# A change to a kernel

A Trainium2 kernel in raw Bass. Each change is traced through the code before it is run; then its result is given, and at the end why.

## The inputs

The reference program's inputs, by name, type and shape:

~~~text
x: float32 [64, 64, 128]
ctx_1024: float32 [64, 64, 128]
g_xattn: float32 [1]
g_ffn: float32 [1]
L0_xattn_ln1_g: float32 [128]
L0_xattn_ln1_b: float32 [128]
L0_xattn_ln2_g: float32 [128]
L0_xattn_ln2_b: float32 [128]
L0_xattn_Wq: float32 [128, 128]
L0_xattn_Wk: float32 [128, 128]
L0_xattn_Wv: float32 [128, 128]
L0_xattn_Wfc: float32 [128, 128]
L0_ffn_Wg: float32 [128, 8]
L0_ffn_Ws1: float32 [128, 256]
L0_ffn_Ws3: float32 [128, 256]
L0_ffn_Ws2: float32 [256, 128]
L0_ffn_We1: float32 [8, 128, 256]
L0_ffn_We3: float32 [8, 128, 256]
L0_ffn_We2: float32 [8, 256, 128]
~~~

## The kernel

This version passes the check below. Parts that the changes do not touch are left out, as marked.

~~~python
from contextlib import ExitStack
import concourse.bass as bass
from concourse import mybir
ALU = mybir.AluOpType
ACT = mybir.ActivationFunctionType
AX_X = mybir.AxisListType.X
F32 = mybir.dt.float32
F32R = mybir.dt.float32r
I32 = mybir.dt.int32
P = 128
EPS = 1e-5
def gated_attention_and_experts(nc, x, ctx_in, g_xattn, g_ffn, ln1_g, ln1_b, ln2_g, ln2_b,
                                wq, wk, wv, wfc, wg, ws1, ws3, ws2, we1, we3, we2, out, w_dram):
    B, L, D = x.shape
    E, _, F = we1.shape
    HEADS = 16
    HD = D // HEADS
    SCALE = float(HD) ** -0.5
    NT = B * L // P
    HG = HEADS // 4
# ... lines 21 to 24 left out
    NC = NT // CH
# ... lines 26 to 36 left out
    FULLS = 12
    HALVES = 7
    DYN = FULLS + HALVES
    SLOTS = E + DYN
    JMAX = T // ROWS
    STARTS = 2 * E + 1
    HIGHEST = E - 1
    TS = T + HALF
    XROWS = E * TS + ROWS
    XW = D + 2
    NOWHERE = 1000.0
    LARGEST = 1e38
    ZROWS = 8
    YROWS = 2 * T + SLOTS * ROWS
    XALL = -(-XROWS // (P * ZROWS)) * P * ZROWS
    WBUF = 4
    OWN = 3
    XT = 3
    YBUF = 4
    RING = 6
    XBUF = 4
    SHARED = NC
    AHEAD = 5
    EARLY = 3
    LB = 4
    MVS = 4 * LB
    UNITS = SHARED + SLOTS
# ... lines 64 to 71 stand in the diff
    assert B % 2 == 0 and L == 64 and D == P and WALL % WSL == 0 and T % ROWS == 0 and NT == 32
    assert (2 * T - E * (HALF + 1)) // ROWS + E <= DYN and (2 * T + E * (HALF - 1)) // HALF - E <= 2 * FULLS + HALVES
    xt = x.rearrange("(t b) l d -> (b l) t d", b=2)
    ct = ctx_in.rearrange("(t b) l d -> (b l) t d", b=2)
    ot = out.rearrange("(t b) l d -> (b l) t d", b=2)
    xs = nc.dram_tensor("expert_rows", (XALL, XW), F32).ap()
    ys = nc.dram_tensor("token_sums", (YROWS, D), F32).ap()
    with ExitStack() as stack:
        def sb(name, shape, dt=F32):
            return stack.enter_context(nc.sbuf_tensor(name, shape, dt))
        def sem(name):
            return stack.enter_context(nc.semaphore(name))
        x_sb = sb("x_sb", [P, NT, D])
        c_sb = sb("c_sb", [P, NT, XW])
        w_raw = sb("w_raw", [P, RING, WSL])
        w_hi = sb("w_hi", [P, WALL], F32R)
        w_lo = sb("w_lo", [P, WALL], F32R)
        xT_hi = sb("xT_hi", [P, NC, CT], F32R)
        xT_lo = sb("xT_lo", [P, NC, CT], F32R)
        wq_sb = sb("wq_sb", [P, D])
# ... lines 92 to 129 left out
        top1 = sb("top1", [P, NT])
        top2 = sb("top2", [P, NT])
        rank = sb("rank", [P, NT])
        first_pick = sb("first_pick", [P, NT])
        lower_first = sb("lower_first", [P, NT])
        lower_second = sb("lower_second", [P, NT])
        share_tmp = sb("share_tmp", [P, 4, NT])
        share = sb("share", [P, NT])
        GT = max(z - a for a, z in GROUPS)
# ... lines 139 to 143 left out
        pos = sb("pos", [P, 2, NT], I32)
# ... lines 145 to 148 left out
        more_than = sb("more_than", [P, 2, E, JMAX])
        earlier = sb("earlier", [P, E + 1, E])
        before_it = sb("before_it", [P, 2, DYN])
        base_row = sb("base_row", [P, STARTS])
        expert_step = sb("expert_step", [P, STARTS])
        spare = gate_tmp[:, :, :].rearrange("p k n -> p (k n)")
        cmp_j = spare[:, 0:2 * E * JMAX].rearrange("p (k e j) -> p k e j", k=2, e=E)
        cmp_e = spare[:, 128:128 + 2 * (E + 1) * E].rearrange("p (k a e) -> p k a e", k=2, e=E)
        started = sb("started", [P, DYN, STARTS])
        weighed = norm[:, :, :, :].rearrange("p b a d -> p (b a d)")[:, 0:DYN * STARTS].rearrange("p (s v) -> p s v", s=DYN)
        blocks_of = sb("blocks_of", [P, 2, E])
        blocks_to = sb("blocks_to", [P, 2, E + 1])
        start_at = sb("start_at", [P, STARTS])
        key_row = sb("key_row", [P, 1 + STARTS])
        key_step = sb("key_step", [P, STARTS])
        place_at = sb("place_at", [P, DYN])
        slot_e = sb("slot_e", [P, DYN])
        few = sb("few", [P, E])
        need = sb("need", [P, E], I32)
        slot_late = sb("slot_late", [P, DYN])
        slot_at = sb("slot_at", [P, DYN])
        slot_w = sb("slot_w", [P, DYN], I32)
        slot_row = sb("slot_row", [P, DYN], I32)
# ... lines 172 to 181 left out
        xrows = c_sb[:, 0:XBUF * CH, :].rearrange("p (m k) d -> p m k d", m=XBUF)
        got1 = c_sb[:, :, :].rearrange("p t d -> p (t d)")[:, 0:NT * D].rearrange("p (t d) -> p t d", d=D)
# ... lines 184 to 189 left out
        ps = stack.enter_context(nc.psum_tensor("ps", [P, 8, 512], F32))
# ... lines 191 to 203 left out
        p_totals = ps[:, 7, 2 * D + 64:2 * D + 64 + E]
        p_logit = ps[:, 7, 2 * D:2 * D + NT * E].rearrange("p (t e) -> p t e", e=E)
# ... lines 206 to 249 left out
        xn2_turned = sem("xn2_turned")
        xT_lo_ready = sem("xT_lo_ready")
        w_hi_ready = sem("w_hi_ready")
        w_split = sem("w_split")
        logits_ready = sem("logits_ready")
        gate_exp = sem("gate_exp")
        route = sem("route")
        g_ready = sem("g_ready")
        u_ready = sem("u_ready")
        h_done = sem("h_done")
        h_hi_done = sem("h_hi_done")
        y_ready = sem("y_ready")
        silu_done = sem("silu_done")
        zeros_set = sem("zeros_set")
        rows_zero = sem("rows_zero")
        tables_ready = sem("tables_ready")
        table_step = sem("table_step")
        counted = sem("counted")
        ranked = sem("ranked")
        pos_ready = sem("pos_ready")
# ... lines 270 to 275 stand in the diff
        xrows_in = [sem(f"xrows{i}_in") for i in range(XBUF)]
        rows_turned = sem("rows_turned")
        rows_hi = sem("rows_hi")
        rows_lo = sem("rows_lo")
        low_done = sem("low_done")
        yT_ready = sem("yT_ready")
        y_turned = sem("y_turned")
        y_taken = sem("y_taken")
        ys_stored = [sem(f"ys{i}_stored") for i in range(YBUF)]
        second_found = sem("second_found")
        scaled = sem("scaled")
        shares_ready = sem("shares_ready")
        got_lower = [sem(f"got_lower{c}") for c in range(NC)]
        got_higher = [sem(f"got_higher{c}") for c in range(NC)]
        lower_added = sem("lower_added")
        result_ready = sem("result_ready")
        block = stack.enter_context(nc.Block())
        FIRST, LAST = -3, NT + 5
        def attention_steps(step, first):
            for t in range(FIRST, LAST + 1):
                step(t, t % 2)
                if t == NT:
# ... lines 298 to 301 left out
        def within(i):
            return not isinstance(i, int) or 0 <= i < NT
        def reused(i, n=2):
            return not isinstance(i, int) or i >= n
# ... lines 306 to 359 left out
            return w_of(n, low)[:, at:at + P]
        def w_down(n, low, f):
            at = UP + f * D
            return w_of(n, low)[:, at:at + D]
        def x_chunk(n):
            return chunk_of(n) if slot_of(n) is None else slot_of(n) % XT
        def xT_tile(t, i):
            flat = t[:, :, :].rearrange("p c t -> p (c t)")
            return flat[:, i * P:(i + 1) * P] if isinstance(i, int) else flat[:, bass.ts(i, P)]
        def splits(t):
            return range(max(2 * (t - WS_FROM), 0), min(2 * (t - WS_FROM) + 2, SPLITS))
        def w_slice(j):
            return slice(j * WSL, (j + 1) * WSL)
        GATE_STEP = [14, 22, 30, None]
        COUNT_STEP = [16, 24, 32, None]
        RANK_STEP = [17, 25, 33, None]
        TAIL_UNIT = 0
        TURN_FROM = 1
        def turned_in(n):
            return [u for u in raised_in(n + 1) if slot_of(u) is not None] if n + 1 < UNITS else []
# ... lines 380 to 386 stand in the diff
        def stats_tiles(t):
            if t < 2:
                return {-2: [4, 5], -1: [6, 7], 0: [8, 9], 1: [10, 11]}.get(t, [])
            return [t + 10] if t + 10 < NT else []
        @block.sync
        def _(sp):
            for k, (i0, i1) in enumerate(zip(IN_FROM, IN_FROM[1:] + [NT])):
                sp.dma_start(c_sb[:, i0:i1, 0:D], ct[:, i0:i1, :]).then_inc(c_in[k], 16)
                sp.dma_start(x_sb[:, i0:i1, :], xt[:, i0:i1, :]).then_inc(x_in[k], 16)
                if k == 0:
                    sp.wait_ge(small_in, 16 * 7)
                    sp.wait_ge(w_in, 64)
            blocks = xs.rearrange("(n p r) d -> n p (r d)", p=P, r=ZROWS)
            def load_slice(j):
                if j >= RING:
                    sp.wait_ge(w_split, j - RING + 1)
                e, part = divmod(j, 3)
                if part < 2:
                    src = ((we1, we3)[part][e] if e < E else (ws1, ws3)[part])
                    to = w_raw[:, j % RING, :]
                else:
                    src = (we2[e] if e < E else ws2).rearrange("(h f) d -> f h d", f=P)
                    to = w_raw[:, j % RING, :].rearrange("p (h d) -> p h d", h=FH)
                sp.dma_start(to, src).then_inc(w_slice_in[j % RING], 16)
            def clear_rows(n):
                sp.dma_start(blocks[n], zeros[:, :]).then_inc(rows_zero, 16)
            for j in range(SPLITS):
                load_slice(j)
                if j == RING - 1:
                    sp.wait_ge(zeros_set, 2)
                    for n in range(CLEARED_FIRST):
                        clear_rows(n)
                if j >= RING:
                    n = CLEARED_FIRST + 2 * (j - RING)
                    for n in range(n, min(n + 2, XALL // (P * ZROWS))):
                        clear_rows(n)
            def load_rows(s):
# ... lines 424 to 433 stand in the diff
                rows = xs[at:at + k * P, :] if d is None else xs[bass.ds(at, k * P), :]
                sp.dma_start(xrows[:, s % XBUF, 0:k, :].rearrange("p k d -> p (k d)"),
                             rows.rearrange("(p r) d -> p (r d)", p=P)).then_inc(xrows_in[s % XBUF], 16)
            def load_weights(d):
                b = d % WBUF
                e = sp.value_load(slot_w[0:1, d:d + 1], min_val=0, max_val=(E - 1) * EW)
                if d >= WBUF:
                    sp.wait_ge(y_ready, unit_of(HIGHEST + d - WBUF) + 1)
                elif d >= OWN:
                    sp.wait_ge(g_ready, FIRST_PIECE[AHEAD])
                for low, of in ((False, w_hi), (True, w_lo)):
                    sp.dma_start(wbuf(b, low).bitcast(F32), of[:, bass.ds(e, EW)].bitcast(F32)).then_inc(wbuf_in[b], 16)
            sp.wait_ge(need_ready, 1)
            sp.wait_ge(scattered, MOST)
            for s in range(XBUF):
                load_rows(s)
            sp.wait_ge(w_split, SPLITS)
            sp.wait_ge(slots_ready, 1)
            for d in range(OWN):
                load_weights(d)
# ... lines 454 to 457 left out
            for s in range(SLOTS):
                if s + XBUF + 2 < SLOTS:
                    load_rows(s + XBUF + 2)
                if found_of(s) is not None and found_of(s) + WBUF < DYN:
                    load_weights(found_of(s) + WBUF)
            def load_sums(to, at, landed):
                for c in range(NC):
                    if to is got2 and c >= AHEAD:
                        sp.wait_ge(g_ready, FIRST_PIECE[unit_of_chunk(c) + 1])
                    sp.dma_start(to[:, c * CH:(c + 1) * CH, :].rearrange("p t d -> p (t d)"),
                                 ys[at + c * CT:at + (c + 1) * CT, :].rearrange("(p r) d -> p (r d)", p=P)).then_inc(
                                     landed[c], 16)
            sp.wait_ge(rows_lo, SLOTS)
            for m in range(YBUF):
                sp.wait_ge(ys_stored[m], all_stores(m, 1))
            load_sums(got1, 0, got_lower)
            sp.wait_ge(y_ready, unit_of(SLOTS))
            for m in range(YBUF):
                sp.wait_ge(ys_stored[m], all_stores(m))
            load_sums(got2, T, got_higher)
            for c in range(NC):
                o = slice(c * CH, (c + 1) * CH)
                sp.wait_ge(result_ready, c + 1)
                sp.dma_start(ot[:, o, :], x_sb[:, o, :]).then_inc(out_done, 16)
            sp.wait_ge(out_done, 16 * NC)
        @block.gpsimd
        def _(pool):
# ... lines 485 to 505 left out
            def tables(part):
                exact = dict(channel_multiplier=0, allow_small_or_imprecise_dtypes=True)
                if part == 0:
# ... lines 509 to 511 left out
                    pool.iota(c_sb[:, :, D].rearrange("p (c k) -> p c k", k=CH), [[CT, NC], [1, CH]], base=0,
                              channel_multiplier=CH, allow_small_or_imprecise_dtypes=True).then_inc(table_step, 1)
                if part == 1:
                    pool.wait_ge(table_step, 1)
                    pool.tensor_scalar(c_sb[:, :, D], c_sb[:, :, D], 1.0 / T, None, ALU.mult)
# ... lines 517 to 523 left out
                    pool.iota(carry[:, 0, :], [[TS // P, E]], base=0, channel_multiplier=0,
                              allow_small_or_imprecise_dtypes=True).then_inc(table_step, 1)
                if part == 2:
                    pool.wait_ge(table_step, 2)
                    pool.affine_select(out=not_before[:, :], in_=not_before[:, :], compare_op=ALU.is_ge, fill=0.0, base=0,
                                       pattern=[[-1, P]], channel_multiplier=1)
                    pool.affine_select(out=earlier[:, :, :], in_=earlier[:, :, :], compare_op=ALU.is_ge, fill=0.0, base=-1,
                                       pattern=[[1, E + 1], [-1, E]], channel_multiplier=0)
                    for n, t in begins.items():
                        pool.memset(t[:, :].rearrange("p (e t) -> p e t", e=E)[:, :, 0:1], 0.0)
                if part == 3:
                    for k, least in enumerate((ROWS, HALF)):
                        pool.iota(more_than[:, k, :, :], [[TS, E], [ROWS, JMAX]], base=least, **exact)
                    for k in range(2):
                        pool.iota(before_it[:, k, 0:FULLS], [[1, FULLS]], base=0, **exact)
                    pool.iota(before_it[:, 0, FULLS:DYN], [[1, HALVES]], base=FULLS, **exact)
                    pool.iota(before_it[:, 1, FULLS:DYN], [[0, HALVES]], base=FULLS, **exact)
                    pool.iota(base_row[:, 0:2 * E], [[0, 2], [TS, E]], base=HALF, **exact)
                    pool.iota(base_row[:, 2 * E:STARTS], [[0, 1]], base=E * TS, **exact)
                    pool.iota(key_row[:, 0:1], [[0, 1]], base=0, **exact)
# ... lines 544 to 558 stand in the diff
                at = k * SC + 1
                if part == 0:
                    pool.wait_ge(aggr_done, (k + 1) * LB)
                    if k > 0:
                        pool.wait_ge(scale_ready, k)
                    pool.tensor_tensor(var_eps[:, :, :], mv[:, o, :, 1], eps[:, :, :], ALU.add).then_inc(scale_step, 1)
                    pool.wait_ge(scale_step, at + 1)
                    pool.tensor_tensor(one, var_eps[:, :, 1], minus_half[:, :, 1], ALU.pow).then_inc(scale_step, 1)
                if part == 1:
                    pool.wait_ge(scale_step, at + 2)
                    pool.tensor_tensor(var_x[:, :], mv[:, o, 1, 1], one, ALU.mult).then_inc(scale_step, 1)
                    pool.wait_ge(scale_step, at + 3)
                    pool.tensor_tensor(var_x[:, :], var_x[:, :], one, ALU.mult).then_inc(scale_step, 1)
                    pool.wait_ge(scale_step, at + 4)
                    pool.tensor_tensor(var_x[:, :], var_x[:, :], eps[:, :, 0], ALU.add).then_inc(scale_step, 1)
                if part == 2:
                    pool.wait_ge(scale_step, at + 5)
                    pool.tensor_tensor(rstd_b[:, :], var_x[:, :], minus_half[:, :, 0], ALU.pow).then_inc(scale_step, 1)
                    pool.wait_ge(scale_step, at + 6)
                    pool.tensor_tensor(one, rstd_b[:, :], one, ALU.mult).then_inc(scale_step, 1)
                if part == 3:
                    pool.wait_ge(scale_step, at + 7)
                    pool.tensor_tensor(scale_in[:, o, 0], var_eps[:, :, 0], minus_half[:, :, 0],
                                       ALU.pow).then_inc(scale_ready, 1)
            SC = 7
            def step(t, b):
                m = 1 - b
                i = t + 1
                if within(i):
                    pool.wait_ge(k_out, i + 1)
                    if reused(i):
                        pool.wait_ge(s_ready, i - 1)
                    shape = [P, 2, HG, L]
                    pool.tensor_tensor(k_mask[:, m, :, :, :],
                                       k_st[:, m, :, :].unsqueeze(2).broadcast_to(shape),
                                       head_mask[:, :].unsqueeze(1).unsqueeze(3).broadcast_to(shape),
                                       ALU.mult).then_inc(k_masked, 1)
                i = t - 4
                if within(i):
# ... lines 598 to 610 stand in the diff
                    s = w_slice(j)
                    pool.tensor_tensor(w_lo[:, s], w_raw[:, j % RING, :], w_hi[:, s].bitcast(F32),
                                       ALU.subtract).then_inc(w_split, 1)
                if t == 0:
                    for part in range(4):
                        scale_first(1, part)
                if t >= 2 and (t + 6) // LB < NT // LB:
                    scale_first((t + 6) // LB, (t + 6) % LB)
# ... lines 619 to 625 stand in the diff
                for k in range(groups_of(s)):
                    pool.indirect_dma_start(out=ys, out_offset=bass.IndirectOffsetOnAxis(y_at[:, s, k:k + 1], 0),
                                            in_=yrows(s)[:, k * D:(k + 1) * D], in_offset=None).then_inc(
# ... lines 629 to 635 stand in the diff
                        scatter(i)
                if n >= TURN_FROM and slot_of(n - 1) is not None:
                    scatter_sums(n - 1)
            for part in range(4):
                scale_first(0, part)
            attention_steps(step, lambda: None)
            expert_units(unit)
        @block.scalar
        def _(act):
            for t, src in ((wq_sb, wq), (wk_sb, wk), (wv_sb, wv), (wfc_sb, wfc)):
                act.dma_start(t[:, :], src).then_inc(w_in, 16)
            for k, src in enumerate((ln1_g, ln1_b, ln2_g, ln2_b)):
                act.dma_start(ln_sb[:, k:k + 1], src.rearrange("(d a) -> d a", a=1)).then_inc(small_in, 16)
            for k, src in enumerate((g_xattn, g_ffn)):
                act.dma_start(gate_raw[:, k:k + 1], src.partition_broadcast(P)).then_inc(small_in, 16)
            act.dma_start(wg_raw[:, :], wg).then_inc(small_in, 16)
            act.wait_ge(small_in, 16 * 7)
            act.activation(gate[:, :], gate_raw[:, :], ACT.Tanh).then_inc(gate_ready, 1)
            def gate_exponentials(g):
                t0, t1 = GROUPS[g]
# ... lines 656 to 660 left out
            def step(t, b):
# ... lines 662 to 666 left out
                if within(t):
                    if isinstance(t, int) and t == 0:
# ... lines 669 to 686 left out
                if t in GATE_STEP:
                    if t > NT:
                        act.wait_ge(x2_ready, NT)
# ... lines 690 to 722 left out
            def silu(n):
                for q in pieces_of(n):
# ... lines 725 to 727 left out
                    else:
                        act.wait_ge(o_ready, NT)
# ... lines 730 to 750 left out
            def unit(n):
                if n == TAIL_UNIT:
# ... lines 753 to 773 left out
        def _(dve):
# ... lines 775 to 781 left out
            def then(instruction):
                count[0] += 1
                instruction.then_inc(route, 1)
                dve.wait_ge(route, count[0])
            def routing(g, part):
                t0, t1 = GROUPS[g]
# ... lines 788 to 790 left out
                late = order[:, :].unsqueeze(1).broadcast_to(full)
                def spread(v):
                    return v.unsqueeze(2).broadcast_to(full)
                def turned(v):
                    return v[:, 0:E * m].rearrange("p (e t) -> p t e", e=E)
                def pick(scores, top, which, picked):
                    then(dve.tensor_tensor(key, scores, spread(top), ALU.is_equal))
                    then(dve.tensor_tensor(key, key, late, ALU.mult))
                    then(dve.tensor_reduce(which, key, AX_X, ALU.max))
                    then(dve.tensor_tensor(picked, key, spread(which), ALU.is_equal))
                if part == 0:
                    if g == 0:
                        then(dve.tensor_scalar(gate3[:, :], gate[:, 1:2], 1.0 / 3.0, None, ALU.mult))
# ... lines 804 to 810 left out
                if part == 2:
                    then(dve.scalar_tensor_tensor(out=gt2, in0=pick1, scalar=2.0 * LARGEST, in1=gt, op0=ALU.mult,
                                                  op1=ALU.add))
                    then(dve.tensor_reduce(top2[:, tiles], gt2, AX_X, ALU.min))
                if part == 3:
                    pick(gt2, top2[:, tiles], rank[:, tiles], pick2)
                    then(dve.tensor_tensor(c_sb[:, tiles, D + 1], first_pick[:, tiles], rank[:, tiles], ALU.max))
                if part == 4:
# ... lines 819 to 821 left out
                    then(dve.tensor_tensor_scan(out=so_far[:, 0:E * m], data0=begins[m][:, :],
                                                data1=chosen[:, 0:E * m], initial=0.0, op0=ALU.mult, op1=ALU.add))
                    sums = so_far[:, 0:E * m].rearrange("p (e t) -> p e t", e=E)[:, :, m - 1]
                    dve.tensor_tensor(carry[:, g + 1, :], carry[:, g, :], sums, ALU.add).then_inc(counted, 1)
            def places(g):
                t0, t1 = GROUPS[g]
                tiles, m = slice(t0, t1), t1 - t0
                both = [P, 2, m, E]
                picks = gate_tmp[:, 2:4, 0:m * E].rearrange("p k (t e) -> p k t e", e=E)
                at = gate_tmp[:, 0:2, 0:m * E].rearrange("p k (t e) -> p k t e", e=E)
                dve.wait_ge(ranked, g + 1)
                then(dve.tensor_tensor(at, p_rank[:, 0:E * m].rearrange("p (e t) -> p t e", e=E).unsqueeze(1)
                                       .broadcast_to(both), picks, ALU.mult))
                then(dve.tensor_reduce(place_of[:, :, 0:m], at, AX_X, ALU.add))
                dve.tensor_copy(pos[:, :, tiles], place_of[:, :, 0:m]).then_inc(pos_ready, 1)
            def shares(part):
                if part == 0:
                    dve.reciprocal(top1[:, :], top1[:, :])
                    then(dve.reciprocal(top2[:, :], top2[:, :]))
                    then(dve.tensor_tensor(share[:, :], top1[:, :], top2[:, :], ALU.add))
                if part == 1:
                    then(dve.reciprocal(share[:, :], share[:, :]))
                    then(dve.tensor_scalar(share[:, :], share[:, :], gate3[:, 0:1], None, ALU.mult))
                    then(dve.tensor_tensor(top1[:, :], top1[:, :], share[:, :], ALU.mult))
                if part == 2:
                    dve.tensor_tensor(lower_first[:, :], first_pick[:, :], rank[:, :], ALU.is_gt)
                    then(dve.tensor_tensor(lower_second[:, :], rank[:, :], first_pick[:, :], ALU.is_gt))
                    then(dve.tensor_tensor(top2[:, :], top2[:, :], share[:, :], ALU.mult))
                if part == 3:
                    dve.tensor_tensor(share_tmp[:, 0, :], top1[:, :], lower_first[:, :], ALU.mult)
                    dve.tensor_tensor(share_tmp[:, 1, :], top2[:, :], lower_second[:, :], ALU.mult)
                    dve.tensor_tensor(share_tmp[:, 2, :], top1[:, :], lower_second[:, :], ALU.mult)
                    then(dve.tensor_tensor(share_tmp[:, 3, :], top2[:, :], lower_first[:, :], ALU.mult))
# ... lines 855 to 868 stand in the diff
                then(dve.tensor_tensor(cmp_e[:, :, :, :], earlier[:, :, :].unsqueeze(1).broadcast_to(shape),
                                       blocks_of[:, :, :].unsqueeze(2).broadcast_to(shape), ALU.mult))
                then(dve.tensor_reduce(blocks_to[:, :, :], cmp_e[:, :, :, :], AX_X, ALU.add))
                fulls = blocks_to[:, 0, E:E + 1]
                dve.tensor_scalar(start_at[:, 0:E], blocks_to[:, 0, 0:E], 2.0, None, ALU.mult)
                then(dve.scalar_tensor_tensor(out=start_at[:, E:STARTS], in0=fulls.broadcast_to([P, E + 1]), scalar=2.0,
                                              in1=blocks_to[:, 1, :], op0=ALU.mult, op1=ALU.add))
                then(dve.scalar_tensor_tensor(out=key_row[:, 1:1 + STARTS], in0=start_at[:, :], scalar=-float(HALF),
                                              in1=base_row[:, :], op0=ALU.mult, op1=ALU.add))
                odd = key_row[:, 1 + E:1 + 2 * E]
                then(dve.scalar_tensor_tensor(out=odd, in0=blocks_of[:, 0, :], scalar=float(ROWS), in1=odd,
                                              op0=ALU.mult, op1=ALU.add))
# ... lines 881 to 891 stand in the diff
                then(dve.tensor_scalar(slot_late[:, :], slot_e[:, :], -1.0, float(E), ALU.mult, ALU.add))
                then(dve.scalar_tensor_tensor(out=slot_at[:, :], in0=place_at[:, :], scalar=float(HALF),
                                              in1=slot_at[:, :], op0=ALU.mult, op1=ALU.add))
                dve.tensor_scalar(slot_row[:, :], slot_at[:, :], float(E * TS), None, ALU.min).then_inc(slots_ready, 1)
# ... lines 896 to 902 stand in the diff
                    dve.wait_ge(scale_ready, i // LB + 1)
                    if reused(i):
                        dve.wait_ge(norm_turned, i - 1)
                    o = i % MVS
                    dve.tensor_scalar(norm[:, b, 0, :], c_sb[:, i, 0:D], mv[:, o, 0, 0:1], scale_in[:, o, 0:1],
                                      ALU.subtract, ALU.mult)
                    dve.tensor_scalar(norm[:, b, 1, :], x_sb[:, i, :], mv[:, o, 1, 0:1], scale_in[:, o, 1:2],
                                      ALU.subtract, ALU.mult).then_inc(norm_ready, 1)
            def first_stats(tiles):
                for j, i in enumerate(tiles):
                    if i in IN_FROM:
                        dve.wait_ge(c_in[IN_FROM.index(i)], 16)
                        dve.wait_ge(x_in[IN_FROM.index(i)], 16)
                    if i >= 2:
                        dve.wait_ge(aggr_done, i - 1)
                    dve.bn_stats(stats[:, i % 2, 0, :], c_sb[:, i, 0:D])
                    dve.bn_stats(stats[:, i % 2, 1, :], x_sb[:, i, :]).then_inc(stats_done, 1)
            def first_aggregates(tiles):
                for i in tiles:
                    dve.wait_ge(stats_done, i + 1)
                    dve.bn_aggr(mv[:, i % MVS, 0, :], stats[:, i % 2, 0, :])
                    dve.bn_aggr(mv[:, i % MVS, 1, :], stats[:, i % 2, 1, :]).then_inc(aggr_done, 1)
            def step(t, b):
# ... lines 926 to 931 left out
                norm_first = isinstance(t, int) and t < 1
                if norm_first:
                    normalise(t + 2, b)
                if within(t):
# ... lines 936 to 944 left out
                    dve.tensor_tensor(prob[:, b, :, :], p_s,
                                      row_max[:, b, :].unsqueeze(2).broadcast_to([P, HEADS, L]),
# ... lines 947 to 956 left out
                if within(i):
                    dve.wait_ge(scale2_ready, i + 1)
                    dve.tensor_scalar(c_sb[:, i, 0:D], x_sb[:, i, :], mv2[:, b, 0:1], rstd2[:, b:b + 1], ALU.subtract,
                                      ALU.mult).then_inc(xn2_ready, 1)
# ... lines 961 to 967 left out
                if within(i):
                    if isinstance(i, int) and i == 0:
                        dve.wait_ge(gate_ready, 1)
                    dve.scalar_tensor_tensor(out=x_sb[:, i, :], in0=p_out, scalar=gate[:, 0:1], in1=x_sb[:, i, :],
                                             op0=ALU.mult, op1=ALU.add).then_inc(x2_ready, 1)
# ... lines 973 to 983 left out
                if within(i):
# ... lines 985 to 988 left out
                    dve.tensor_tensor(attnT[:, m, :], p_oT, inv_sum[:, :], ALU.mult).then_inc(attn_ready, 1)
# ... lines 990 to 993 left out
            def hidden(units, between):
                raised = [q for n in units for q in pieces_of(n)]
                for q in raised:
# ... lines 997 to 1000 left out
                    dve.tensor_tensor(h[:, q % 2, :], ps[:, up_bank(q, 1), :], act_g[:, q % 2, :],
                                      ALU.mult).then_inc(h_done, 1)
# ... lines 1003 to 1009 left out
            def low_rows(n):
# ... lines 1011 to 1015 left out
                dve.scalar_tensor_tensor(out=second[:, s % 2, 0:k], in0=xrows[:, s % XBUF, 0:k, D + 1],
                                         scalar=float(E - expert_of(s)) if found_of(s) is None else
# ... lines 1018 to 1021 left out
                c = x_chunk(n)
                dve.tensor_tensor(xT_lo[:, c, 0:w], ps[:, 7, 0:w], xT_hi[:, c, 0:w].bitcast(F32), ALU.subtract)
                dve.wait_ge(second_found, s + 1)
                dve.scalar_tensor_tensor(out=y_at[:, s, 0:k], in0=second[:, s % 2, 0:k], scalar=float(T),
                                         in1=nowhere[:, s, 0:k], op0=ALU.mult, op1=ALU.min).then_inc(rows_lo, 1)
            def add_sums(n):
                dve.wait_ge(y_turned, n + 1)
                s = slot_of(n)
                if s is None:
                    c = chunk_of(n)
                    to = x_sb[:, c * CH:(c + 1) * CH, :].rearrange("p t d -> p (t d)")
                    dve.scalar_tensor_tensor(out=to, in0=ps[:, 6, :], scalar=gate3[:, 0:1], in1=to, op0=ALU.mult,
                                             op1=ALU.add).then_inc(y_taken, 1)
                else:
                    if s >= YBUF:
                        dve.wait_ge(ys_stored[s % YBUF], stores(s))
                    dve.tensor_copy(yrows(s), ps[:, 6, 0:columns(n)]).then_inc(y_taken, 1)
            def unit(n):
                if n == TAIL_UNIT:
                    for part in range(5):
# ... lines 1042 to 1050 stand in the diff
                    if n >= TURN_FROM:
                        add_sums(n - 1)
                hidden(raised_in(n), sums)
            def combine():
                dve.wait_ge(y_taken, UNITS)
                for c in range(NC):
                    dve.wait_ge(scaled, c + 1)
                    o = slice(c * CH, (c + 1) * CH)
                    dve.tensor_tensor(x_sb[:, o, :], x_sb[:, o, :], got1[:, o, :], ALU.add).then_inc(lower_added, 1)
                dve.wait_ge(shares_ready, 1)
                for c in range(NC):
                    dve.wait_ge(lower_added, c + 1)
                    dve.wait_ge(got_higher[c], 16)
                    for i in range(c * CH, (c + 1) * CH):
                        last = dve.scalar_tensor_tensor(out=x_sb[:, i, :], in0=got2[:, i, :], scalar=top2[:, i:i + 1],
                                                        in1=x_sb[:, i, :], op0=ALU.mult, op1=ALU.add)
                    last.then_inc(result_ready, 1)
            for i in range(0, LB, 2):
                first_stats([i, i + 1])
                first_aggregates([i, i + 1])
# ... lines 1071 to 1075 left out
        def _(pe):
            pe.wait_ge(consts_ready, 1)
            pe.wait_ge(w_in, 64)
            def count_before(g):
                t0, t1 = GROUPS[g]
# ... lines 1081 to 1084 left out
                pe.matmul(p_rank[:, 0:m].rearrange("p (e t) -> p e t", e=E), ones[:, :],
                          carry[:, g, :].unsqueeze(2).broadcast_to([P, E, t1 - t0]), start=False,
                          stop=True).then_inc(ranked, 1)
            def step(t, b):
                m = 1 - b
                if t == NT:
                    pe.wait_ge(w_split, SPLITS)
                    pe.wait_ge(xT_lo_ready, 2 * CH)
                    pe.wait_ge(s_shifted, NT)
# ... lines 1094 to 1121 left out
                if within(t - 3) or within(t - 6):
                    pe.wait_ge(x2_ready, min(t - 2, NT) if isinstance(t, int) else t - 2)
                i = t - 6
                if within(i):
                    pe.wait_ge(xT_f32_ready, i + 1)
                    if t > NT and t in GATE_STEP:
# ... lines 1128 to 1130 left out
                if t in RANK_STEP:
                    if t == RANK_STEP[EARLY - 1]:
                        pe.wait_ge(counted, EARLY)
                        pe.matmul(p_totals, ones[:, :], carry[:, EARLY, :], start=True, stop=True).then_inc(first_totals, 1)
# ... lines 1135 to 1172 left out
                if within(i):
# ... lines 1174 to 1176 left out
                    if isinstance(t, int) and t == NT + 1:
                        pe.wait_ge(attn_ready, NT)
                    pe.transpose(x2_bank(t), c_sb[:, i, 0:D], ident[:, :]).then_inc(xn2_turned, 1)
# ... lines 1180 to 1218 left out
                    if d is not None:
                        pe.wait_ge(wbuf_in[d % WBUF], 32 * (d // WBUF + 1))
                for q in pieces_of(n):
                    up_piece(n, q)
            def down(n):
                m = n % 2
                for f in range(FH):
                    q = piece_of(n, f)
                    pe.wait_ge(low_done, q + 1)
                    if f == 0 and n >= 2:
                        pe.wait_ge(yT_ready, n - 1)
                    o = ps[:, 4 + m, 0:columns(n)]
                    hi = h_hi[:, q % 4, in_piece(n, f)]
                    pe.matmul(o, w_down(n, False, f), hi, start=f == 0, stop=False)
                    pe.matmul(o, w_down(n, True, f), hi, start=False, stop=False)
                    last = pe.matmul(o, w_down(n, False, f), h_lo[:, q % 4, in_piece(n, f)], start=False, stop=f == FH - 1)
                last.then_inc(y_ready, 1)
            def turn_rows(n):
                s = slot_of(n)
                pe.wait_ge(xrows_in[s % XBUF], 16 * (s // XBUF + 1))
# ... lines 1239 to 1245 stand in the diff
            def turn_sums(n):
                pe.wait_ge(yT_ready, n + 1)
                if n == 0:
                    pe.wait_ge(xT_f32_ready, NT - 3)
                else:
                    pe.wait_ge(y_taken, n)
                for k in range(columns(n) // P):
                    last = pe.transpose(ps[:, 6, k * P:(k + 1) * P], yT[:, n % 2, k * P:(k + 1) * P], ident[:, :])
                last.then_inc(y_turned, 1)
            def first():
                pe.wait_ge(xT_f32_ready, NT - 4)
                up_piece(0, 1)
            def unit(n):
                if n == TAIL_UNIT + 1:
                    pe.wait_ge(gate_exp, NG)
                    pe.wait_ge(counted, NG)
                    pe.matmul(p_totals, ones[:, :], carry[:, NG, :], start=True, stop=True).then_inc(totals_ready, 1)
                    count_before(NG - 1)
                turned, raised = turned_in(n), raised_in(n)
                for slot in turned[:1]:
# ... lines 1266 to 1282 left out
def kernel(**inputs):
# ... lines 1284 to 1289 left out
    for name in _INS:
        a = _np.ascontiguousarray(inputs[name])
        arrays[f"in_{name}_dram"] = a
        args.append(nc.dram_tensor(f"in_{name}_dram", a.shape, _mybir.dt.from_np(a.dtype), kind="ExternalInput").ap())
    for i, (shape, dtype) in enumerate(_OUTS):
        dt = _mybir.dt.from_np(_np.dtype(dtype))
        args.append(nc.dram_tensor(f"out_{i}_dram", shape, dt, kind="ExternalOutput").ap())
# ... lines 1297 to 1301 left out
~~~

## The check

Each version is built for the chip and then run in the instruction-level simulator with its race detector on. The run must end, and the outputs must be finite and agree with the reference within bounds. A version can fail by a data race, a semaphore race, a deadlock, NaN or inf, wrong values, a read of memory that it has not written, or a refusal by the build. The simulator fills memory that was never written with NaN and refuses most reads of bytes that still belong to an earlier tile.

## Change 1, to the kernel above

~~~diff
--- before.py
+++ after.py
@@ -64,8 +64,9 @@
     GROUPS = [(0, 8), (8, 16), (16, 24), (24, 32)]
     NG = len(GROUPS)
     LATE_FROM = GROUPS[EARLY][0]
-    MOST = 16 * 2 * LATE_FROM
-    ALL = 16 * 2 * NT
+    MOST = 16 * (2 * LATE_FROM - 1)
+    SENT_ONE = 16
+    LATE = SENT_ONE + 16 * 2 * (NT - LATE_FROM)
     QW = 4 * HD
     QT = D // QW
     NHP = HEADS // 2
@@ -270,6 +271,8 @@
         totals_ready = sem("totals_ready")
         slots_ready = sem("slots_ready")
         scattered = sem("scattered")
+        scattered_late = sem("scattered_late")
+        totals_taken = sem("totals_taken")
         first_totals = sem("first_totals")
         need_ready = sem("need_ready")
         wbuf_in = [sem(f"wbuf{i}_in") for i in range(WBUF)]
@@ -380,7 +383,7 @@
         def scatter_tiles(t):
             if 18 <= t < NT:
                 return range(t - 18, t - 17)
-            return {NT: [14], NT + 1: [15], NT + 2: [16], NT + 3: [17], NT + 4: [18], NT + 5: [19]}.get(t, [])
+            return {NT: [14], NT + 1: [15], NT + 3: [16]}.get(t, [])
         def x2_bank(t):
             return p_x2 if t <= NT else p_x2_turn if t == NT + 1 else p_x2_late
         IN_FROM = [0, 4, 8, 20]
@@ -424,10 +427,10 @@
                 e, d = expert_of(s), found_of(s)
                 at = e * TS if d is None else sp.value_load(slot_row[0:1, d:d + 1], min_val=0, max_val=XROWS - ROWS)
                 if d is None:
-                    landed = sp.value_load(need[0:1, e:e + 1], min_val=MOST, max_val=ALL)
-                    sp.wait_ge(scattered, landed)
+                    landed = sp.value_load(need[0:1, e:e + 1], min_val=SENT_ONE, max_val=LATE)
+                    sp.wait_ge(scattered_late, landed)
                 else:
-                    sp.wait_ge(scattered, ALL)
+                    sp.wait_ge(scattered_late, LATE)
                 if s >= XBUF:
                     sp.wait_ge(rows_lo, s - XBUF + 1)
                 k = groups_of(s)
@@ -544,15 +547,16 @@
                     for v0, v1, by in ((0, 1, 0.0), (1, E, 1.0), (E, E + 1, 1.0 - E), (E + 1, 2 * E, 1.0)):
                         pool.memset(expert_step[:, v0:v1], by)
                     pool.memset(expert_step[:, 2 * E:STARTS], 0.0).then_inc(tables_ready, 1)
-            def scatter(i):
+            def scatter(i, picks=(0, 1)):
                 pool.wait_ge(pos_ready, 1 + [i < z for _, z in GROUPS].index(True))
                 if i == 0:
                     pool.wait_ge(rows_zero, 16 * (XALL // (P * ZROWS)))
-                if i == LATE_FROM:
-                    pool.wait_ge(scattered, MOST)
-                for k in range(2):
+                if i == GROUPS[1][0]:
+                    pool.wait_ge(scattered_late, SENT_ONE)
+                for k in picks:
                     pool.indirect_dma_start(out=xs, out_offset=bass.IndirectOffsetOnAxis(pos[:, k, i:i + 1], 0),
-                                            in_=c_sb[:, i, :], in_offset=None).then_inc(scattered, 16)
+                                            in_=c_sb[:, i, :], in_offset=None).then_inc(
+                                                scattered_late if i >= LATE_FROM or i == k == 0 else scattered, 16)
             def scale_first(k, part):
                 o = slice(k * LB % MVS, k * LB % MVS + LB)
                 one = scale_in[:, o, 1]
@@ -598,13 +602,17 @@
                     pool.wait_ge(var2_done, i + 1)
                     pool.tensor_tensor(rstd2[:, b:b + 1], var2_eps[:, b:b + 1], minus_half[:, 0, 0:1],
                                        ALU.pow).then_inc(scale2_ready, 1)
+                drain = isinstance(t, int) and t >= NT
+                if drain:
+                    for i in scatter_tiles(t):
+                        scatter(i, (0,))
                 i = t - 5
                 if within(i):
                     pool.wait_ge(xT_f32_ready, i + 1)
                     pool.tensor_tensor(xT_tile(xT_lo, i), xT_f32[:, m, :], xT_tile(xT_hi, i).bitcast(F32),
                                        ALU.subtract).then_inc(xT_lo_ready, 1)
                 i = t - 4
-                if within(i) and not scatter_tiles(t):
+                if within(i) and not drain and not scatter_tiles(t):
                     pool.wait_ge(xn2_ready, i + 1)
                 for j in splits(t):
                     pool.wait_ge(w_hi_ready, j + 1)
@@ -619,7 +627,7 @@
                 if 0 <= t < 4:
                     tables(t)
                 for i in scatter_tiles(t):
-                    scatter(i)
+                    scatter(i, (1,) if drain else (0, 1))
             def scatter_sums(n):
                 s = slot_of(n)
                 pool.wait_ge(y_taken, n + 1)
@@ -629,7 +637,7 @@
                                                 ys_stored[s % YBUF], 16)
             def unit(n):
                 if n == TAIL_UNIT:
-                    for i in range(20, 24):
+                    for i in range(17, 24):
                         scatter(i)
                 if n == TAIL_UNIT + 1:
                     for i in range(24, 32):
@@ -855,14 +863,15 @@
                 if part == 4:
                     dve.tensor_tensor(top1[:, :], share_tmp[:, 0, :], share_tmp[:, 1, :], ALU.add)
                     dve.tensor_tensor(top2[:, :], share_tmp[:, 2, :], share_tmp[:, 3, :], ALU.add).then_inc(shares_ready, 1)
-            def slot_table():
-                def over(v, shape, axis):
-                    return v.unsqueeze(axis).broadcast_to(shape)
+            def take_totals():
                 dve.wait_ge(totals_ready, 1)
                 everyone = [P, 2, E, JMAX]
-                then(dve.tensor_tensor(cmp_j[:, :, :, :],
-                                       p_totals.unsqueeze(1).unsqueeze(3).broadcast_to(everyone), more_than[:, :, :, :],
-                                       ALU.is_gt))
+                dve.tensor_tensor(cmp_j[:, :, :, :], p_totals.unsqueeze(1).unsqueeze(3).broadcast_to(everyone),
+                                  more_than[:, :, :, :], ALU.is_gt).then_inc(totals_taken, 1)
+            def over(v, shape, axis):
+                return v.unsqueeze(axis).broadcast_to(shape)
+            def slot_starts():
+                dve.wait_ge(totals_taken, 1)
                 then(dve.tensor_reduce(blocks_of[:, :, :], cmp_j[:, :, :, :], AX_X, ALU.add))
                 then(dve.tensor_tensor(blocks_of[:, 1, :], blocks_of[:, 1, :], blocks_of[:, 0, :], ALU.subtract))
                 shape = [P, 2, E + 1, E]
@@ -881,11 +890,14 @@
                 dve.tensor_tensor(key_step[:, :], key_row[:, 1:1 + STARTS], key_row[:, 0:STARTS], ALU.subtract)
                 then(dve.scalar_tensor_tensor(out=place_at[:, :], in0=before_it[:, 1, :], scalar=fulls,
                                               in1=before_it[:, 0, :], op0=ALU.min, op1=ALU.add))
+            def slot_experts():
                 shape = [P, DYN, STARTS]
                 then(dve.tensor_tensor(started[:, :, :], over(place_at[:, :], shape, 2), over(start_at[:, :], shape, 1),
                                        ALU.is_ge))
                 then(dve.tensor_tensor(weighed[:, :, :], started[:, :, :], over(expert_step[:, :], shape, 1), ALU.mult))
                 then(dve.tensor_reduce(slot_e[:, :], weighed[:, :, :], AX_X, ALU.add))
+            def slot_rows():
+                shape = [P, DYN, STARTS]
                 then(dve.tensor_tensor(weighed[:, :, :], started[:, :, :], over(key_step[:, :], shape, 1), ALU.mult))
                 then(dve.tensor_reduce(slot_at[:, :], weighed[:, :, :], AX_X, ALU.add))
                 then(dve.tensor_scalar(slot_w[:, :], slot_e[:, :], float(EW), None, ALU.mult))
@@ -896,7 +908,7 @@
             def needs():
                 dve.wait_ge(first_totals, 1)
                 then(dve.tensor_tensor(few[:, :], p_totals, more_than[:, 1, :, 0], ALU.is_lt))
-                dve.tensor_scalar(need[:, :], few[:, :], float(ALL - MOST), float(MOST), ALU.mult,
+                dve.tensor_scalar(need[:, :], few[:, :], float(LATE - SENT_ONE), float(SENT_ONE), ALU.mult,
                                   ALU.add).then_inc(need_ready, 1)
             def normalise(i, b):
                 if within(i):
@@ -1042,9 +1054,15 @@
                         routing(NG - 1, part)
                 if n == TAIL_UNIT + 1:
                     places(NG - 1)
-                    slot_table()
-                if TAIL_UNIT + 2 <= n < TAIL_UNIT + 7:
-                    shares(n - TAIL_UNIT - 2)
+                    take_totals()
+                if n == TAIL_UNIT + 2:
+                    slot_starts()
+                if n == TAIL_UNIT + 3:
+                    slot_experts()
+                if n == TAIL_UNIT + 4:
+                    slot_rows()
+                if TAIL_UNIT + 5 <= n < TAIL_UNIT + 10:
+                    shares(n - TAIL_UNIT - 5)
                 for slot in turned_in(n):
                     low_rows(slot)
                 def sums():
@@ -1239,7 +1257,7 @@
                 if s > 0:
                     pe.wait_ge(rows_lo, s)
                 else:
-                    pe.wait_ge(slots_ready, 1)
+                    pe.wait_ge(totals_taken, 1)
                 for k in range(groups_of(s)):
                     last = pe.transpose(ps[:, 7, k * P:(k + 1) * P], xrows[:, s % XBUF, k, 0:D], ident[:, :])
                 last.then_inc(rows_turned, 1)
~~~

### Trace

1. Hunks in order.
- Constants: `MOST` becomes 16*(2*24-1) = 752. `ALL` goes. `SENT_ONE` = 16 and `LATE` = 16+16*2*8 = 272 arrive.
- Semaphores: `scattered_late` and `totals_taken` are added.
- `scatter_tiles`: tail steps 32, 33 and 35 take tiles 14, 15 and 16.
- `load_rows`: waits move to `scattered_late`.
- `scatter`: takes `picks`, a wait at tile 8, and a choice of semaphore.
- Pool step: pick 0 goes before the `xT_lo` subtraction when t >= 32, pick 1 stays at the end. The `xn2_ready` guard gains `not drain`.
- Pool unit 0: tiles 17..23.
- DVE: `slot_table` is cut into `take_totals`, `slot_starts`, `slot_experts`, `slot_rows`, run in units 1, 2, 3, 4. `shares` moves to units 5..9.
- `needs`: new constants.
- PE `turn_rows(0)`: waits `totals_taken` instead of `slots_ready`.

2. Tile coverage. Steps 18..31 give tiles 0..13. Steps 32, 33 and 35 give 14, 15 and 16. Unit 0 gives 17..23 and unit 1 gives 24..31. In tail steps, `scatter(i, (0,))` and `scatter(i, (1,) if drain else (0, 1))` together issue each pick once; with t < 32 `drain` is false and both picks go at the end. Every (tile, pick) is issued exactly once.

3. Counts. `scattered_late if i >= LATE_FROM or i == k == 0 else scattered`: tiles 0..23 make 48 DMAs, and one, (0, 0), goes to the late semaphore. 47*16 = 752 = `MOST`. The late semaphore gets 16 + 16 DMAs*16 = 272 = `LATE`. Both totals are reachable and exact.

4. Can a wait for 16 on `scattered_late` be met by a mixture? The Trainium skill's DMA page warns that two in-flight DMAs sharing a semaphore can fill a count early. Here the queue waits at tile 8: `if i == GROUPS[1][0]: pool.wait_ge(scattered_late, SENT_ONE)`. Only (0, 0) has been issued on it by then (t = 18, against t = 26). The late DMAs are issued from tile 24 by the same Pool stream, after that wait. So 16 is reached by (0, 0) alone, and SP's wait for 16 means the same thing. SP's wait for 272 needs every increment. SP's wait `sp.wait_ge(scattered, MOST)` is for the full total, so partial completions in any order cannot satisfy it.

5. Does removal of `if i == LATE_FROM: pool.wait_ge(scattered, MOST)` lose an order? Its use was to keep late increments from mixing into `scattered`. They now go elsewhere. No late DMA touches a byte that an early one must have finished reading: each reads its own `c_sb[:, i, :]`. The destination rows are given by `pos`, distinct per token pick, as before.

6. `xrows` aliases the first `XBUF * CH` tiles of `c_sb`, so `load_rows` overwrites scatter sources. With T = 4096 and a 512-column chunk in `add_sums` (whole bank 6), CH is 4, and this is tiles 0..15. SP waits 752 for all DMAs of tiles 0..23 but (0, 0), then `landed` of at least 16 for (0, 0). Both precede the first write. `got1` overlays everything, and SP has waited `LATE` in its dynamic loads earlier in its own stream. Closed.

7. `needs`: `few` times 256 plus 16 gives 16 or 272, inside `min_val=SENT_ONE, max_val=LATE`. A false `few` means that an expert already holds at least HALF rows from tiles 0..23, and `MOST` plus 16 covers those. A true `few` waits for everything. The conversion to I32 is exact.

8. Does the earlier pick 0 make a cycle in the tail? At t = 32, tile 14 needs `pos_ready` 2, already waited by Pool for tile 8 at t = 26. Tile 15 is the same. Tile 16 needs 3, the first wait for it. It formerly stood at the end of step 34 and now stands inside step 35, which is later in the Pool's stream, with all of step 34 issued. So it withholds less from DVE and PE than the earlier placement, not more. `pos_ready` 3 comes from `places(2)`, after `RANK_STEP` 33. Pool work of step 35 that now follows it (`xT_lo` of tile 30) also followed the old wait. No new cycle.

9. Is the normalised row of tile 14 or 16 written before its scatter reads it? `pos_ready` for the group follows the rank of a whole group, which follows logits of the transposed rows, so all `xn2_ready` writes of the group precede it. The guard skipped `xn2_ready` at t = 32..35 already through `scatter_tiles`; `not drain` keeps t = 34 skipped, now that no tile is listed there. The consumers of that step have their own waits: `xT_f32_ready` for `xT_lo`, `w_hi_ready` for the splits.

10. `take_totals` writes `cmp_j` in `gate_tmp`, after `places(NG - 1)`. Its `at` products occupy the same rows, but `then(dve.tensor_reduce(place_of...))` waits for their last read. The completion raises `totals_taken`, and `slot_starts` begins with `dve.wait_ge(totals_taken, 1)`, so the reduce does not read early; the skill's VectorE page says DRAIN alone does not secure this. `count[0]` stays right because this instruction raises no `route`.

11. What can touch the split tables between units? `gate_tmp` was last needed by routing and places; `weighed` in `norm` belongs to attention. `hidden`, `low_rows` and `add_sums` as printed write neither. `place_at` is inside `then`; `key_step` precedes it and is read only after further `then` waits. `shape` is defined anew in `slot_experts` and `slot_rows`, `fulls` is used only in `slot_starts`, and `over` is now in the enclosing scope. Names close.

12. PE bank 7. `turn_rows(0)` writes columns from 0 of bank 7, where `p_totals` sits at 320. The PSUM page makes any simultaneous access by two engines in one bank and quadrant a collision. The last DVE read of `p_totals` is the one that raises `totals_taken`. `places(3)` read `p_rank` before it, under `then`. `slot_starts` and later pieces read SBUF only. `gate_exp` was waited by PE in unit 1. So the shorter wait still covers the bank.

13. Did `slots_ready` protect anything else for slot 0? Its data come by `xrows_in`. Its `low_rows` uses `float(E - expert_of(s))`, not `slot_late`, as slot 0 is not a found slot. Found slots come after the first `HIGHEST` = 7 fixed ones. `slot_rows` runs in unit 4 and stands before `low_rows` in a unit's text; `slot_late` is waited through `route`.

14. Deadlock over delayed `slots_ready`. SP blocks there after issuing rows for slots 0..3. DVE reaching unit 4 may need `low_rows` of the first slots, which need those loads and PE under `totals_taken`, not `slots_ready`. A fifth slot turned before unit 4 would need SP past the wait. `raised_in` is left out; `AHEAD` = 5, with `unit_of_chunk(c) + 1` treated apart from that chunk on, indicates shared chunks first, so one or two slots at most are turned by then. Late scatters in Pool unit 1 need only `places(3)` in DVE unit 1.

15. `shares` ends in unit 9 of UNITS = 8+E+19. `shares_ready` is consumed in `combine`, which follows; `top1` scaling needs `got_lower`, loaded only after `rows_lo` reaches SLOTS. The exact waiter on Act or Pool is left out, but its data are late.

16. No fault was found. The riskiest access is PE's transpose into bank 7 after the shortened wait, closed by `.then_inc(totals_taken, 1)` on the last bank reader. Next is the reuse of `c_sb` by `xrows`, closed by 752 plus 16. The residue is the unseen unit order in step 14. The forecast is a pass.

Verdict before the run: it passes the check (chance of passing: 87 in 100).

### Result

The version passed the check.

## Why change 1 passed

A near version failed with a semaphore race:

~~~text
SemaphoreRace: SP (I-158) waits for semaphore $178 scattered_late >= 1, which can be met by Pool (I-1584) (incremented it to 16) and also by Pool (I-1633) (incremented it to 240): on hardware the wait may pass after either.
~~~

From that version to this one:

~~~diff
--- before.py
+++ after.py
@@ -65,7 +65,7 @@
     NG = len(GROUPS)
     LATE_FROM = GROUPS[EARLY][0]
-    MOST = 16 * 2 * LATE_FROM
-    ANY = 1
-    LATE = 16 * 2 * (NT - LATE_FROM)
+    MOST = 16 * (2 * LATE_FROM - 1)
+    SENT_ONE = 16
+    LATE = SENT_ONE + 16 * 2 * (NT - LATE_FROM)
     QW = 4 * HD
     QT = D // QW
@@ -428,5 +428,5 @@
                 at = e * TS if d is None else sp.value_load(slot_row[0:1, d:d + 1], min_val=0, max_val=XROWS - ROWS)
                 if d is None:
-                    landed = sp.value_load(need[0:1, e:e + 1], min_val=ANY, max_val=LATE)
+                    landed = sp.value_load(need[0:1, e:e + 1], min_val=SENT_ONE, max_val=LATE)
                     sp.wait_ge(scattered_late, landed)
                 else:
@@ -552,8 +552,10 @@
                 if i == 0:
                     pool.wait_ge(rows_zero, 16 * (XALL // (P * ZROWS)))
+                if i == GROUPS[1][0]:
+                    pool.wait_ge(scattered_late, SENT_ONE)
                 for k in picks:
                     pool.indirect_dma_start(out=xs, out_offset=bass.IndirectOffsetOnAxis(pos[:, k, i:i + 1], 0),
                                             in_=c_sb[:, i, :], in_offset=None).then_inc(
-                                                scattered if i < LATE_FROM else scattered_late, 16)
+                                                scattered_late if i >= LATE_FROM or i == k == 0 else scattered, 16)
             def scale_first(k, part):
                 o = slice(k * LB % MVS, k * LB % MVS + LB)
@@ -907,5 +909,5 @@
                 dve.wait_ge(first_totals, 1)
                 then(dve.tensor_tensor(few[:, :], p_totals, more_than[:, 1, :, 0], ALU.is_lt))
-                dve.tensor_scalar(need[:, :], few[:, :], float(LATE - ANY), float(ANY), ALU.mult,
+                dve.tensor_scalar(need[:, :], few[:, :], float(LATE - SENT_ONE), float(SENT_ONE), ALU.mult,
                                   ALU.add).then_inc(need_ready, 1)
             def normalise(i, b):
~~~

The riskiest place is the new semaphore `scattered_late`, on which SP waits for a value loaded at run time: `landed` is 16 or 272. It holds because the low value has one possible source. Of the DMAs of tiles 0 to 23, `i == k == 0` sends only that of tile 0, pick 0, to that semaphore. Before any DMA of tile 8 or later is issued, Pool passes `if i == GROUPS[1][0]: pool.wait_ge(scattered_late, SENT_ONE)`. The sixteen DMAs of tiles 24 to 31 come later in the same Pool stream, so they cannot help to reach 16. The high value, 16+16*16 = 272, needs every increment.

The near version had `ANY = 1` and sent only the late DMAs to the semaphore, with no Pool wait on it between them. SP's "nothing more needed" wait for 1 could then be met by whichever late DMA landed first. The message says this: `scattered_late >= 1` can be met by Pool (I-1584), which made it 16, and by Pool (I-1633), which made it 240. The rule comes from the message: a wait that different unordered increments can meet is a race. The DMA page supports the cause, since the completions of DMAs in flight are not ordered and may fill one another's counts. `MOST` fell by 16 to 752 because one early DMA moved away.

On a chip. No chip run of this version is shown, and a pass in the simulator leaves that open.

The trace in hindsight. The forecast was right. Step 4 decided it, with the count in step 3: 47*16 = 752 and 16+256 = 272 check. Step 8 recounts as true: tiles 14 and 15 are below 16, so group 2, and tile 16 is the first of group 3; the old table has `NT + 2: [16]`, which is step 34, and the new `NT + 3` puts pick 0 inside step 35. Steps 12 to 15 rest partly on left-out lines, and step 14 on a guess about unit order; the run settles the deadlock doubt and the bank 7 doubt in the simulator only.

To carry over. When a run-time value chooses between a low and a full wait on a DMA semaphore, check that each increment which the low value does not count is ordered after the increments that it counts, as by the issuing queue's wait here, or after the wait itself.
